# A change to a kernel

A Trainium2 kernel in Tile for eight cores. Each change is traced through the code before it is run; then its result is given, and at the end why.

## The inputs

From the reference program:

~~~python
kernel_name = 'mk_macaron_d1_jaxref_r4_257eb4'
_drawn_inputs = setup_float32
def setup_float32(seed: int=0):
    np.random.seed(seed)
    _w = jnp.asarray
    def _L0_attn_setup():
        import jax, jax.numpy as jnp
        import numpy as np
        MASK_VAL = -1000000000.0
        D_MODEL = 256
        N_HEADS = 16
        key = jax.random.key(0)
        ks = jax.random.split(key, 7)
        b, n, d = (2, 512, D_MODEL)
        def xavier(k, shape):
            fan_in, fan_out = (shape[1], shape[0])
            lim = float(np.sqrt(6.0 / (fan_in + fan_out)))
            return jax.random.uniform(k, shape, jnp.float32, -lim, lim)
        return {'x': jax.random.normal(ks[0], (b, n, d), jnp.float32), 'Wq': xavier(ks[1], (d, d)), 'bq': jnp.zeros((d,), jnp.float32), 'Wkv': xavier(ks[2], (2 * d, d)), 'bkv': jnp.zeros((2 * d,), jnp.float32), 'Wo': xavier(ks[3], (d, d)), 'bo': jnp.zeros((d,), jnp.float32)}
    _L0_attn_in = _L0_attn_setup()
    def _L0_ffn_setup():
        import jax, jax.numpy as jnp
        import numpy as np
        CAPACITY_FACTOR = 1.25
        key = jax.random.key(0)
        ks = jax.random.split(key, 6)
        B, S, H, E = (4, 1024, 256, 8)
        scale = 1.0 / np.sqrt(H)
        return {'tokens': jax.random.normal(ks[0], (B, S, H), dtype=jnp.float32), 'gate_w': jax.random.normal(ks[1], (E, H), dtype=jnp.float32) * scale, 'w1': jax.random.normal(ks[2], (E, H, H), dtype=jnp.float32) * scale, 'b1': jax.random.normal(ks[3], (E, H), dtype=jnp.float32) * 0.01, 'w2': jax.random.normal(ks[4], (E, H, H), dtype=jnp.float32) * scale, 'b2': jax.random.normal(ks[5], (E, H), dtype=jnp.float32) * 0.01}
    _L0_ffn_in = _L0_ffn_setup()
    _d = {'L0_attn_x': _L0_attn_in['x'], 'L0_attn_Wq': _L0_attn_in['Wq'], 'L0_attn_bq': _L0_attn_in['bq'], 'L0_attn_Wkv': _L0_attn_in['Wkv'], 'L0_attn_bkv': _L0_attn_in['bkv'], 'L0_attn_Wo': _L0_attn_in['Wo'], 'L0_attn_bo': _L0_attn_in['bo'], 'L0_ffn_gate_w': _L0_ffn_in['gate_w'], 'L0_ffn_w1': _L0_ffn_in['w1'], 'L0_ffn_b1': _L0_ffn_in['b1'], 'L0_ffn_w2': _L0_ffn_in['w2'], 'L0_ffn_b2': _L0_ffn_in['b2']}
    _x0 = _d['L0_attn_x']
    _d['L0_attn_x'] = jax.random.normal(jax.random.fold_in(jax.random.key(0), 1), (8, 1024, 256), dtype=_x0.dtype)
    del _x0
    return _d
def setup_float32(seed=0):
    import zlib
    import numpy as np
    out = dict(_drawn_inputs(seed))
    spreads = {'L0_attn_bq': (0.0, 0.8), 'L0_attn_bkv': (0.0, 0.1), 'L0_attn_bo': (0.0, 0.1)}
    factors = {}
    for name, (base, spread) in spreads.items():
        noise = np.random.default_rng([zlib.crc32(name.encode()), seed]).standard_normal(out[name].shape)
        drawn = base * np.exp(spread * noise) if base else spread * noise
        out[name] = jnp.asarray(drawn.astype(out[name].dtype))
    for name, factor in factors.items():
        out[name] = (out[name] * factor).astype(out[name].dtype)
    return out
def setup_inputs():
    return {k: jnp.asarray(v).astype(jnp.bfloat16) for k, v in setup_float32(0).items()}
~~~

## The kernel

This version passes the check below.

~~~python
from concourse import mybir, bass
from concourse.masks import make_identity
BF = mybir.dt.bfloat16
F32 = mybir.dt.float32
I32 = mybir.dt.int32
AF = mybir.ActivationFunctionType
ALU = mybir.AluOpType
AX = mybir.AxisListType
RANKS = [list(range(8))]
EPS = 1e-5
CAP = 1280.0
def input_shard_spec():
    return {"L0_attn_x": (("core_a", "core_b", "hbm"), None, None)}
class K:
    pass
def load_all(k):
    nc, c = k.nc, k.const
    ins = k.ins
    x = ins["L0_attn_x"]
    k.xs = [c.tile([128, 2, 256], BF, name=f"xs{u}") for u in range(4)]
    k.wq = c.tile([128, 2, 256], BF, name="wq")
    k.wkv = c.tile([128, 4, 256], BF, name="wkv")
    k.wo = c.tile([128, 2, 256], BF, name="wo")
    k.gate = c.tile([8, 256], BF, name="gate")
    k.brow = c.tile([1, 4, 256], BF, name="brow")
    warm = c.tile([1, 2], F32, name="warm")
    nc.gpsimd.memset(warm[:], 0.0)
    def ldx(u, eng):
        eng.dma_start(out=k.xs[u][:], in_=x[0, 256 * u:256 * u + 256, :].rearrange("(t p) d -> p t d", p=128))
    wkv = ins["L0_attn_Wkv"][:, :].rearrange("(o p) i -> p o i", p=128)
    ldx(0, nc.sync)
    nc.scalar.dma_start(out=k.wq[:], in_=ins["L0_attn_Wq"][:, :].rearrange("(o p) i -> p o i", p=128))
    nc.sync.dma_start(out=k.wkv[:, 0:2], in_=wkv[:, 0:2])
    nc.scalar.dma_start(out=k.brow[:, 0, :], in_=ins["L0_attn_bq"][None, :])
    nc.scalar.dma_start(out=k.brow[:, 1:3, :], in_=ins["L0_attn_bkv"][None, :].rearrange("a (t d) -> a t d", t=2))
    nc.scalar.activation(warm[:], warm[:], AF.Exp)
    ldx(1, nc.sync)
    nc.sync.dma_start(out=k.wkv[:, 2:4], in_=wkv[:, 2:4])
    nc.sync.dma_start(out=k.gate[:], in_=ins["L0_ffn_gate_w"][:, :])
    nc.sync.dma_start(out=k.wo[:], in_=ins["L0_attn_Wo"][:, :].rearrange("(o p) i -> p o i", p=128))
    nc.sync.dma_start(out=k.brow[:, 3, :], in_=ins["L0_attn_bo"][None, :])
    ldx(2, nc.sync)
    ldx(3, nc.sync)
def constants(k):
    nc, c = k.nc, k.const
    k.ident = c.tile([128, 128], BF, name="ident")
    make_identity(nc, k.ident[:])
    k.ones = c.tile([128, 128], BF, name="ones")
    nc.vector.memset(k.ones[:], 1.0)
    k.mhalf = c.tile([128, 2], F32, name="mhalf")
    nc.vector.memset(k.mhalf[:], -0.5)
    k.wqT = c.tile([128, 2, 16, 32], BF, name="wqT")
    k.wkT = c.tile([128, 2, 16, 32], BF, name="wkT")
    nc.vector.memset(k.wqT[:], 0.0)
    nc.vector.memset(k.wkT[:], 0.0)
    k.pad = c.tile([1, 2, 16, 32], BF, name="pad")
    nc.gpsimd.memset(k.pad[:], 0.0)
    nc.gpsimd.memset(k.pad[:, 1, :, 16:17], 1.0)
    k.mask = c.tile([128, 192], BF, name="mask")
    nc.gpsimd.memset(k.mask[:], 1.0)
    for (p0, c0) in ((0, 0), (64, 0), (64, 64), (0, 128)):
        nc.gpsimd.affine_select(out=k.mask[p0:p0 + 64, c0:c0 + 64], in_=k.mask[p0:p0 + 64, c0:c0 + 64],
                                compare_op=ALU.is_ge, fill=0.0, base=0, pattern=[[1, 64]], channel_multiplier=-1)
    k.zer = c.tile([1, 512], BF, name="zer")
    nc.vector.memset(k.zer[:], 0.0)
    k.wvT = c.tile([128, 2, 256], BF, name="wvT")
    k.woT = c.tile([128, 2, 264], BF, name="woT")
    k.wgl = c.tile([128, 2, 8], BF, name="wgl")
    k.cm1 = c.tile([128, 8], F32, name="cm1")
    k.cm2 = c.tile([128, 8], F32, name="cm2")
    nc.vector.memset(k.cm1[:], 0.0)
    nc.vector.memset(k.cm2[:], 0.0)
    k.l1s = c.tile([128, 8, 8], F32, name="l1s")
    k.rstd = c.tile([128, 8], F32, name="rstd")
    k.v, k.vr, k.vz = [], [], []
def make_v(k):
    nc, c = k.nc, k.const
    u = len(k.v)
    v = c.tile([128, 2, 16, 17], BF, name=f"v{u}")
    vr = c.tile([128, 16, 17], BF, name=f"vr{u}")
    vz = c.tile([128, 2, 16, 17], BF, name=f"vz{u}")
    nc.gpsimd.memset(v[:, :, :, 16], 1.0)
    nc.gpsimd.memset(vr[:, :, 16], 1.0)
    nc.gpsimd.memset(vz[64:128, 0], 0.0)
    nc.gpsimd.memset(vz[0:64, 1], 0.0)
    k.v.append(v)
    k.vr.append(vr)
    k.vz.append(vz)
def psA(k, shape=(128, 512), dtype=F32):
    return k.pA.tile(list(shape), dtype, name="A", tag="A")
def psS(k, shape=(128, 2, 512), dtype=F32):
    return k.pS.tile(list(shape), dtype, name="S", tag="S")
def weights_qk(k):
    nc = k.nc
    ps = psS(k, (128, 2, 1024), BF)
    for i, src in enumerate((k.wq, k.wkv)):
        for db in range(2):
            for ob in range(2):
                nc.tensor.transpose(ps[:, i, db * 256 + ob * 128: db * 256 + ob * 128 + 128],
                                    src[:, ob, db * 128:db * 128 + 128], k.ident[:])
        nc.scalar.copy((k.wqT, k.wkT)[i][:, :, :, 0:16], ps[:, i, 0:512].rearrange("p (d h j) -> p d h j", d=2, h=16))
    nc.gpsimd.tensor_copy(k.pad[:, :, :, 0:16], k.brow[:, 0:2, :].rearrange("a t (h j) -> a t h j", h=16))
    pb = psA(k)
    for i in range(2):
        for g in range(4):
            nc.tensor.matmul(pb[:, i * 4 + g:i * 4 + g + 1], k.pad[:, i, 4 * g:4 * g + 4, :].rearrange("a h j -> a (h j)"),
                             k.ones[0:1, 0:1], start=True, stop=True)
    k.bqk = k.const.tile([128, 8], F32, name="bqk")
    nc.scalar.copy(k.bqk[:], pb[:, 0:8])
def weights_v(k):
    nc = k.nc
    ps = psA(k, (128, 1024), BF)
    for db in range(2):
        for ob in range(2):
            nc.tensor.transpose(ps[:, db * 256 + ob * 128: db * 256 + ob * 128 + 128],
                                k.wkv[:, 2 + ob, db * 128:db * 128 + 128], k.ident[:])
    nc.vector.tensor_copy(k.wvT[:], ps[:, 0:512].rearrange("p (d o) -> p d o", d=2))
def weights_rest(k):
    nc, c = k.nc, k.const
    gf = c.tile([8, 256], F32, name="gf")
    gm = c.tile([8, 1], F32, name="gm")
    nc.vector.tensor_reduce(out=gm[:], in_=k.gate[:], op=ALU.add, axis=AX.X)
    nc.vector.tensor_scalar(out=gm[:], in0=gm[:], scalar1=1.0 / 256.0, scalar2=None, op0=ALU.mult)
    nc.vector.tensor_scalar(out=gf[:], in0=k.gate[:], scalar1=gm[:, 0:1], scalar2=None, op0=ALU.subtract)
    ghl = c.tile([8, 2, 256], BF, name="ghl")
    nc.vector.tensor_copy(ghl[:, 0, :], gf[:])
    nc.vector.tensor_sub(ghl[:, 1, :], gf[:], ghl[:, 0, :])
    pg = psA(k, (128, 1024), BF)
    for i in range(2):
        for db in range(2):
            nc.tensor.transpose(pg[:, (i * 2 + db) * 8:(i * 2 + db) * 8 + 8], ghl[:, i, db * 128:db * 128 + 128], k.ident[0:8, 0:8])
    k.gT = c.tile([128, 2, 2, 8], BF, name="gT")
    nc.vector.tensor_copy(k.gT[:].rearrange("p a b e -> p (a b e)"), pg[:, 0:32])
def weights_out(k):
    nc, c = k.nc, k.const
    ps = psA(k, (128, 1024), BF)
    for fb in range(2):
        for ob in range(2):
            nc.tensor.transpose(ps[:, fb * 256 + ob * 128: fb * 256 + ob * 128 + 128],
                                k.wo[:, ob, fb * 128:fb * 128 + 128], k.ident[:])
    nc.vector.tensor_copy(k.woT[:, :, 0:256], ps[:, 0:512].rearrange("p (f o) -> p f o", f=2))
    pw = psA(k)
    for fb in range(2):
        n = 0
        for ob in range(2):
            for i in range(2):
                nc.tensor.matmul(pw[:, fb * 8:fb * 8 + 8], k.wo[:, ob, fb * 128:fb * 128 + 128], k.gT[:, i, ob, :],
                                 start=(n == 0), stop=(n == 3))
                n += 1
    for i in range(2):
        for b in range(2):
            nc.tensor.matmul(pw[:, 16 + i * 2 + b:17 + i * 2 + b], k.brow[:, 2 + i, b * 128:b * 128 + 128], k.ones[0:1, 0:1],
                             start=True, stop=True)
    wgf = c.tile([128, 2, 8], F32, name="wgf")
    bcol = c.tile([128, 4], BF, name="bcol")
    nc.vector.tensor_copy(wgf[:].rearrange("p a e -> p (a e)"), pw[:, 0:16])
    nc.vector.tensor_copy(bcol[:], pw[:, 16:20])
    nc.vector.tensor_copy(k.woT[:, :, 256:264], wgf[:])
    nc.vector.tensor_sub(k.wgl[:], wgf[:], k.woT[:, :, 256:264])
    pc = psA(k)
    nc.tensor.matmul(pc[0:1, 0:256], k.ones[0:1, 0:1], k.brow[:, 3, :], start=True, stop=False)
    nc.tensor.matmul(pc[0:1, 256:264], bcol[:, 2:3], k.gT[:, 0, 0, :], start=False, stop=False)
    nc.tensor.matmul(pc[0:1, 256:264], bcol[:, 3:4], k.gT[:, 0, 1, :], start=False, stop=False)
    nc.tensor.matmul(pc[0:1, 256:264], bcol[:, 2:3], k.gT[:, 1, 0, :], start=False, stop=False)
    nc.tensor.matmul(pc[0:1, 256:264], bcol[:, 3:4], k.gT[:, 1, 1, :], start=False, stop=False)
    for fb in range(2):
        nc.tensor.matmul(pc[0:1, 256:264], bcol[:, fb:fb + 1], k.wgl[:, fb, :], start=False, stop=False)
        nc.tensor.matmul(pc[0:1, 0:264], bcol[:, fb:fb + 1], k.woT[:, fb, :], start=False, stop=(fb == 1))
    cf = c.tile([1, 264], F32, name="cf")
    k.crow = c.tile([1, 2, 264], BF, name="crow")
    nc.vector.tensor_copy(cf[:], pc[0:1, 0:264])
    nc.vector.tensor_copy(k.crow[:, 0, :], cf[:])
    nc.vector.tensor_sub(k.crow[:, 1, :], cf[:], k.crow[:, 0, :])
def ln_pair(k, u, ps_tile):
    nc, w = k.nc, k.work
    xs = k.xs[u]
    mv = w.tile([128, 2, 2], F32, name="mv")
    ve = w.tile([128, 2], F32, name="ve")
    for t in range(2):
        st = w.tile([128, 6], F32, name="st")
        nc.vector.bn_stats(out=st[:], in_=xs[:, t, :])
        nc.vector.bn_aggr(out=mv[:, t, :], in_=st[:])
    nc.vector.tensor_scalar(out=ve[:], in0=mv[:, :, 1], scalar1=EPS, scalar2=None, op0=ALU.add)
    rstd = k.rstd[:, 2 * u:2 * u + 2]
    nc.gpsimd.tensor_tensor(out=rstd, in0=ve[:], in1=k.mhalf[:], op=ALU.pow)
    xn = w.tile([128, 2, 256], BF, name="xn")
    for t in range(2):
        nc.vector.tensor_scalar(out=xn[:, t, :], in0=xs[:, t, :], scalar1=mv[:, t, 0:1], scalar2=k.rstd[:, 2 * u + t:2 * u + t + 1],
                                op0=ALU.subtract, op1=ALU.mult)
    std = k.const.tile([128, 2], F32, name=f"std{u}")
    nc.vector.tensor_mul(std[:], ve[:], rstd)
    for t in range(2):
        for db in range(2):
            nc.tensor.transpose(ps_tile[:, db * 256 + t * 128:db * 256 + t * 128 + 128], xn[:, t, db * 128:db * 128 + 128], k.ident[:])
    xT = k.const.tile([128, 2, 256], BF, name=f"xT{u}")
    nc.vector.tensor_copy(xT[:], ps_tile[:, 0:512].rearrange("p (d n) -> p d n", d=2))
    return xT, std
def qk_proj(k, u, xT, wT, bcol, name, get, act=False):
    nc = k.nc
    dst = k.const.tile([128, 4, 256], BF, name=f"{name}{u}")
    for half in range(2):
        ps = get(half)
        for gi in range(2):
            g = half * 2 + gi
            for db in range(2):
                nc.tensor.matmul(ps[:, gi * 256:gi * 256 + 256], wT[:, db, 4 * g:4 * g + 4, :].rearrange("p h j -> p (h j)"),
                                 xT[:, db, :], start=(db == 0), stop=(db == 1))
            if act:
                nc.scalar.activation(dst[:, g, :], ps[:, gi * 256:gi * 256 + 256], AF.Identity, bias=k.bqk[:, bcol + g:bcol + g + 1])
        if not act:
            nc.vector.tensor_tensor(out=dst[:, 2 * half:2 * half + 2, :], in0=ps[:, 0:512].rearrange("p (g n) -> p g n", g=2),
                                    in1=k.bqk[:, bcol + 2 * half:bcol + 2 * half + 2].unsqueeze(2).to_broadcast([128, 2, 256]), op=ALU.add)
    return dst
def v_proj(k, u, xT):
    nc = k.nc
    make_v(k)
    v, vr, vz = k.v[u], k.vr[u], k.vz[u]
    ps = psA(k)
    for t in range(2):
        for db in range(2):
            nc.tensor.matmul(ps[:, t * 256:t * 256 + 256], xT[:, db, t * 128:t * 128 + 128], k.wvT[:, db, :],
                             start=(db == 0), stop=(db == 1))
    nc.vector.tensor_copy(v[:, :, :, 0:16], ps[:, 0:512].rearrange("p (t h j) -> p t h j", t=2, h=16))
    ps = psA(k)
    for half in range(2):
        src = 128 + 64 * (1 - half)
        for db in range(2):
            nc.tensor.matmul(ps[64 * half:64 * half + 64, 0:256], xT[:, db, src:src + 64], k.wvT[:, db, :],
                             start=(db == 0), stop=(db == 1))
    nc.vector.tensor_copy(vr[:, :, 0:16], ps[:, 0:256].rearrange("p (h j) -> p h j", h=16))
    nc.gpsimd.tensor_copy(vz[0:64, 0], v[0:64, 0])
    nc.gpsimd.tensor_copy(vz[64:128, 1], vr[64:128])
def gate1(k, u, xT, std, ps):
    nc, w = k.nc, k.work
    for t in range(2):
        n = 0
        for db in range(2):
            for i in range(2):
                nc.tensor.matmul(ps[:, 8 * t:8 * t + 8], xT[:, db, t * 128:t * 128 + 128], k.gT[:, i, db, :],
                                 start=(n == 0), stop=(n == 3))
                n += 1
    lg = w.tile([128, 2, 8], F32, name="lg")
    nc.vector.tensor_copy(lg[:].rearrange("p t e -> p (t e)"), ps[:, 0:16])
    for t in range(2):
        m8 = w.tile([128, 8], F32, name="m8")
        nc.vector.max(out=m8[:], in_=lg[:, t, :])
        nc.vector.scalar_tensor_tensor(out=k.cm1[:], in0=lg[:, t, :], scalar=m8[:, 1:2], in1=k.cm1[:], op0=ALU.is_ge, op1=ALU.add)
        nc.vector.tensor_scalar(out=k.l1s[:, 2 * u + t, :], in0=lg[:, t, :], scalar1=std[:, t:t + 1], scalar2=None, op0=ALU.mult)
def project_x(k, u):
    px = psA(k, (128, 1024), BF)
    k.xT.append(ln_pair(k, u, px))
def project_qk(k, u):
    xT = k.xT[u][0]
    if u == 0:
        sq, sk = psS(k), psS(k)
        k.qT.append(qk_proj(k, u, xT, k.wqT, 0, "qT", lambda h: sq[:, h, :]))
        k.kT.append(qk_proj(k, u, xT, k.wkT, 4, "kT", lambda h: sk[:, h, :], act=True))
    else:
        k.qT.append(qk_proj(k, u, xT, k.wqT, 0, "qT", lambda h: psA(k)))
        k.kT.append(qk_proj(k, u, xT, k.wkT, 4, "kT", lambda h: psA(k)))
def project_v(k, u):
    v_proj(k, u, k.xT[u][0])
def project_g(k, u):
    xT, std = k.xT[u]
    gate1(k, u, xT, std, psA(k))
def full_banks(t):
    per_r = []
    for r in range(4):
        blocks = [(4 * g + r, kt) for g in range(4) for kt in range(t)]
        per_r.append([blocks[i:i + 4] for i in range(0, len(blocks), 4)])
    return [("full", t, per_r[r][i]) for i in range(t) for r in range(4)]
def diag_banks(u):
    return [("diag", u, (8 * gg + r, 8 * gg + 4 + r)) for gg in range(2) for r in range(4)]
def emit_scores(k, kind, banks):
    nc = k.nc
    S = psS(k)
    todo = [[] for _ in banks]
    for b, (_, idx, blocks) in enumerate(banks):
        if kind == "full":
            t = idx
            for c, (h, kt) in enumerate(blocks):
                g, r = h // 4, h % 4
                todo[b].append((S[:, b, c * 128:c * 128 + 128],
                                k.kT[kt // 2][32 * r:32 * r + 32, g, (kt % 2) * 128:(kt % 2) * 128 + 128],
                                k.qT[t // 2][32 * r:32 * r + 32, g, (t % 2) * 128:(t % 2) * 128 + 128]))
        else:
            u = idx
            for c, h in enumerate(blocks):
                g, r = h // 4, h % 4
                o = c * 192
                kT, qT = k.kT[u], k.qT[u]
                rr = slice(32 * r, 32 * r + 32)
                for (p0, co, kc, qc, n) in ((0, 0, 0, 0, 128), (64, 0, 128, 128, 64), (64, 64, 64, 64, 64),
                                            (0, 128, 192, 192, 64), (64, 128, 128, 192, 64)):
                    todo[b].append((S[p0:p0 + 64, b, o + co:o + co + n], kT[rr, g, kc:kc + 64], qT[rr, g, qc:qc + n]))
    for i in range(max(len(x) for x in todo)):
        for x in todo:
            if i < len(x):
                nc.tensor.matmul(x[i][0], x[i][1], x[i][2], start=True, stop=True)
    nb = len(banks)
    width = 512 if kind == "full" else 384
    P = k.pp.tile([128, 2, 512], BF, name="P", tag="P")
    nc.scalar.activation(P[:, 0:nb, 0:width], S[:, 0:nb, 0:width], AF.Exp, scale=0.25)
    if kind == "diag":
        pv = P[:, 0:nb, 0:384].rearrange("p b (c n) -> p b c n", c=2)
        nc.vector.tensor_tensor(out=pv, in0=pv, in1=k.mask[:].unsqueeze(1).unsqueeze(1).to_broadcast([128, nb, 2, 192]), op=ALU.mult)
    return P
def get_acc(k, t):
    if t not in k.acc:
        a = psA(k)
        k.acc[t] = a
        k.nc.tensor.matmul(a[:, 0:272], k.zer[:, 0:128], k.zer[:, 0:272], start=True, stop=False, skip_group_check=True)
    return k.acc[t]
def emit_pv(k, kind, banks, P):
    nc = k.nc
    for b, (_, idx, blocks) in enumerate(banks):
        if kind == "full":
            acc = get_acc(k, idx)
            for c, (h, kt) in enumerate(blocks):
                nc.tensor.matmul(acc[:, 17 * h:17 * h + 17], P[:, b, c * 128:c * 128 + 128], k.v[kt // 2][:, kt % 2, h, :],
                                 start=False, stop=False, skip_group_check=True)
        else:
            u = idx
            a0, a1 = get_acc(k, 2 * u), get_acc(k, 2 * u + 1)
            for c, h in enumerate(blocks):
                o = c * 192
                hs = slice(17 * h, 17 * h + 17)
                nc.tensor.matmul(a0[0:64, hs], P[:, b, o:o + 64], k.vz[u][:, 0, h, :], start=False, stop=False, skip_group_check=True)
                nc.tensor.matmul(a1[0:64, hs], P[:, b, o:o + 64], k.vz[u][:, 1, h, :], start=False, stop=False, skip_group_check=True)
                nc.tensor.matmul(a0[64:128, hs], P[:, b, o + 64:o + 128], k.v[u][:, 0, h, :], start=False, stop=False, skip_group_check=True)
                nc.tensor.matmul(a1[64:128, hs], P[:, b, o + 128:o + 192], k.vr[u][:, h, :], start=False, stop=False, skip_group_check=True)
def finish_tile(k, t):
    nc, w = k.nc, k.work
    acc = k.acc.pop(t)
    av = acc[:, 0:272].rearrange("p (h j) -> p h j", h=16)
    rs = w.tile([128, 16], F32, name="rs")
    nc.vector.reciprocal(rs[:], av[:, :, 16])
    on = w.tile([128, 16, 16], BF, name="on")
    nc.vector.tensor_tensor(out=on[:], in0=av[:, :, 0:16], in1=rs[:].unsqueeze(2).to_broadcast([128, 16, 16]), op=ALU.mult)
    pt = psA(k, (128, 1024), BF)
    of = on[:].rearrange("p h j -> p (h j)")
    for fb in range(2):
        nc.tensor.transpose(pt[:, fb * 128:fb * 128 + 128], of[:, fb * 128:fb * 128 + 128], k.ident[:])
    oT = w.tile([128, 2, 128], BF, name="oT")
    nc.vector.tensor_copy(oT[:].rearrange("p a n -> p (a n)"), pt[:, 0:256])
    pj = psA(k)
    nc.tensor.matmul(pj[:, 0:264], k.ones[0:1, :], k.crow[:, 0, :], start=True, stop=False)
    nc.tensor.matmul(pj[:, 0:264], k.ones[0:1, :], k.crow[:, 1, :], start=False, stop=False)
    for fb in range(2):
        nc.tensor.matmul(pj[:, 256:264], oT[:, fb, :], k.wgl[:, fb, :], start=False, stop=False, skip_group_check=True)
    for fb in range(2):
        nc.tensor.matmul(pj[:, 0:264], oT[:, fb, :], k.woT[:, fb, :], start=False, stop=(fb == 1))
    xo = k.const.tile([128, 256], BF, name=f"xo{t}")
    nc.vector.tensor_tensor(out=xo[:], in0=pj[:, 0:256], in1=k.xs[t // 2][:, t % 2, :], op=ALU.add)
    lg = w.tile([128, 8], F32, name="lg2")
    nc.vector.tensor_tensor(out=lg[:], in0=pj[:, 256:264], in1=k.l1s[:, t, :], op=ALU.add)
    m8 = w.tile([128, 8], F32, name="m8")
    nc.vector.max(out=m8[:], in_=lg[:])
    nc.vector.scalar_tensor_tensor(out=k.cm2[:], in0=lg[:], scalar=m8[:, 1:2], in1=k.cm2[:], op0=ALU.is_ge, op1=ALU.add)
    ball = k.ball[t]
    cc = k.cc
    inc = cc.remote_dma_broadcast_einops(ball[:], xo[:], remote_sem=cc.sems[t], repeat="R p f -> S p R f")
    cc.wait_inc(cc.sems[t], inc, acquire=[ball[:]])
    nc.sync.dma_start(out=k.out[:, t * 128:t * 128 + 128, :].rearrange("r p d -> p r d"), in_=ball[:])
def attention(k):
    seq = []
    for u in range(4):
        seq.append(("full", full_banks(2 * u)))
        seq.append(("diag", diag_banks(u)))
        seq.append(("full", full_banks(2 * u + 1)))
    runs = []
    for kind, banks in seq:
        if runs and kind == "full" and runs[-1][0] == "full":
            runs[-1][1].extend(banks)
        else:
            runs.append([kind, list(banks)])
    sets = []
    for kind, banks in runs:
        for i in range(0, len(banks), 2):
            sets.append((kind, banks[i:i + 2]))
    last_of, first_q = {}, {}
    for i, (kind, banks) in enumerate(sets):
        for b in banks:
            for t in ((b[1],) if kind == "full" else (2 * b[1], 2 * b[1] + 1)):
                last_of[t] = i
                first_q.setdefault(t // 2, i)
    hooks = {}
    def at(i, f):
        hooks.setdefault(i, []).append(f)
    at(0, lambda: weights_v(k))
    at(0, lambda: project_x(k, 1))
    at(0, lambda: project_qk(k, 1))
    at(0, lambda: project_v(k, 0))
    at(3, lambda: weights_rest(k))
    at(3, lambda: project_g(k, 0))
    at(3, lambda: weights_out(k))
    at(5, lambda: project_v(k, 1))
    at(6, lambda: project_g(k, 1))
    for u in (2, 3):
        n = first_q[u]
        at(n - 10, lambda u=u: project_x(k, u))
        at(n - 8, lambda u=u: project_qk(k, u))
        at(n - 3, lambda u=u: project_v(k, u))
        at(n - 1, lambda u=u: project_g(k, u))
    pend = []
    def drain_one():
        i, kind, banks, P = pend.pop(0)
        emit_pv(k, kind, banks, P)
        for t in sorted(last_of):
            if last_of[t] == i:
                finish_tile(k, t)
    for i, (kind, banks) in enumerate(sets):
        P = emit_scores(k, kind, banks)
        pend.append((i, kind, banks, P))
        for f in hooks.get(i, ()):
            f()
        while len(pend) > (5 if i < 6 else 3):
            drain_one()
    while pend:
        drain_one()
def kernel(tc, ins, outs):
    nc = tc.nc
    k = K()
    k.nc, k.tc, k.ins, k.out = nc, tc, ins, outs[0]
    k.qT, k.kT, k.acc, k.xT = [], [], {}, []
    with tc.sbuf_pool(name="const", bufs=1) as k.const, tc.sbuf_pool(name="work", bufs=3) as k.work, \
            tc.sbuf_pool(name="pp", bufs=16) as k.pp, \
            tc.psum_pool(name="pS", bufs=3) as k.pS, tc.psum_pool(name="pA", bufs=2) as k.pA:
        load_all(k)
        constants(k)
        k.ball = [k.const.tile([128, 8, 256], BF, name=f"ball{t}") for t in range(8)]
        with tc.collective(replica_groups=RANKS, shared_outs=[b[:] for b in k.ball], sems=8) as k.cc:
            project_x(k, 0)
            weights_qk(k)
            project_qk(k, 0)
            attention(k)
~~~

## The check

Each version is built for the chip and then run in the instruction-level simulator with its race detector on. The run must end, and the outputs must be finite and agree with the reference within bounds. A version can fail by a data race, a semaphore race, a deadlock, NaN or inf, wrong values, a read of memory that it has not written, or a refusal by the build. The simulator fills memory that was never written with NaN and refuses most reads of bytes that still belong to an earlier tile. Tile gives a tile its slot at its first write; tiles of one tag take their slots in the order in which the code first writes them, while other ready work may be reordered; a deadlock over slots is found when the kernel is built.

## Change 1, to the kernel above

~~~diff
--- before.py
+++ after.py
@@ -13,20 +13,23 @@
     return {"L0_attn_x": (("core_a", "core_b", "hbm"), None, None)}
 class K:
     pass
+CHUNKS = [[0], [1], [2, 3], [4, 5], [6, 7]]
+CH = {t: (c, i) for c, ts in enumerate(CHUNKS) for i, t in enumerate(ts)}
 def load_all(k):
     nc, c = k.nc, k.const
     ins = k.ins
     x = ins["L0_attn_x"]
-    k.xs = [c.tile([128, 2, 256], BF, name=f"xs{u}") for u in range(4)]
+    k.xs = [c.tile([128, len(ts), 256], BF, name=f"xs{i}") for i, ts in enumerate(CHUNKS)]
     k.wq = c.tile([128, 2, 256], BF, name="wq")
     k.wkv = c.tile([128, 4, 256], BF, name="wkv")
     k.wo = c.tile([128, 2, 256], BF, name="wo")
     k.gate = c.tile([8, 256], BF, name="gate")
     k.brow = c.tile([1, 4, 256], BF, name="brow")
     warm = c.tile([1, 2], F32, name="warm")
-    nc.gpsimd.memset(warm[:], 0.0)
-    def ldx(u, eng):
-        eng.dma_start(out=k.xs[u][:], in_=x[0, 256 * u:256 * u + 256, :].rearrange("(t p) d -> p t d", p=128))
+    nc.vector.memset(warm[:], 0.0)
+    def ldx(i, eng):
+        a, b = 128 * CHUNKS[i][0], 128 * CHUNKS[i][-1] + 128
+        eng.dma_start(out=k.xs[i][:], in_=x[0, a:b, :].rearrange("(t p) d -> p t d", p=128))
     wkv = ins["L0_attn_Wkv"][:, :].rearrange("(o p) i -> p o i", p=128)
     ldx(0, nc.sync)
     nc.scalar.dma_start(out=k.wq[:], in_=ins["L0_attn_Wq"][:, :].rearrange("(o p) i -> p o i", p=128))
@@ -35,12 +38,13 @@
     nc.scalar.dma_start(out=k.brow[:, 1:3, :], in_=ins["L0_attn_bkv"][None, :].rearrange("a (t d) -> a t d", t=2))
     nc.scalar.activation(warm[:], warm[:], AF.Exp)
     ldx(1, nc.sync)
+    ldx(2, nc.sync)
     nc.sync.dma_start(out=k.wkv[:, 2:4], in_=wkv[:, 2:4])
     nc.sync.dma_start(out=k.gate[:], in_=ins["L0_ffn_gate_w"][:, :])
     nc.sync.dma_start(out=k.wo[:], in_=ins["L0_attn_Wo"][:, :].rearrange("(o p) i -> p o i", p=128))
     nc.sync.dma_start(out=k.brow[:, 3, :], in_=ins["L0_attn_bo"][None, :])
-    ldx(2, nc.sync)
     ldx(3, nc.sync)
+    ldx(4, nc.sync)
 def constants(k):
     nc, c = k.nc, k.const
     k.ident = c.tile([128, 128], BF, name="ident")
@@ -72,20 +76,6 @@
     nc.vector.memset(k.cm2[:], 0.0)
     k.l1s = c.tile([128, 8, 8], F32, name="l1s")
     k.rstd = c.tile([128, 8], F32, name="rstd")
-    k.v, k.vr, k.vz = [], [], []
-def make_v(k):
-    nc, c = k.nc, k.const
-    u = len(k.v)
-    v = c.tile([128, 2, 16, 17], BF, name=f"v{u}")
-    vr = c.tile([128, 16, 17], BF, name=f"vr{u}")
-    vz = c.tile([128, 2, 16, 17], BF, name=f"vz{u}")
-    nc.gpsimd.memset(v[:, :, :, 16], 1.0)
-    nc.gpsimd.memset(vr[:, :, 16], 1.0)
-    nc.gpsimd.memset(vz[64:128, 0], 0.0)
-    nc.gpsimd.memset(vz[0:64, 1], 0.0)
-    k.v.append(v)
-    k.vr.append(vr)
-    k.vz.append(vz)
 def psA(k, shape=(128, 512), dtype=F32):
     return k.pA.tile(list(shape), dtype, name="A", tag="A")
 def psS(k, shape=(128, 2, 512), dtype=F32):
@@ -171,128 +161,145 @@
     nc.vector.tensor_copy(cf[:], pc[0:1, 0:264])
     nc.vector.tensor_copy(k.crow[:, 0, :], cf[:])
     nc.vector.tensor_sub(k.crow[:, 1, :], cf[:], k.crow[:, 0, :])
-def ln_pair(k, u, ps_tile):
+def ln_stats(k, c):
     nc, w = k.nc, k.work
-    xs = k.xs[u]
-    mv = w.tile([128, 2, 2], F32, name="mv")
-    ve = w.tile([128, 2], F32, name="ve")
-    for t in range(2):
+    n = len(CHUNKS[c])
+    xs = k.xs[c]
+    t0 = CHUNKS[c][0]
+    mv = k.const.tile([128, n, 2], F32, name=f"mv{c}")
+    ve = k.const.tile([128, n], F32, name=f"ve{c}")
+    for t in range(n):
         st = w.tile([128, 6], F32, name="st")
         nc.vector.bn_stats(out=st[:], in_=xs[:, t, :])
         nc.vector.bn_aggr(out=mv[:, t, :], in_=st[:])
     nc.vector.tensor_scalar(out=ve[:], in0=mv[:, :, 1], scalar1=EPS, scalar2=None, op0=ALU.add)
-    rstd = k.rstd[:, 2 * u:2 * u + 2]
-    nc.gpsimd.tensor_tensor(out=rstd, in0=ve[:], in1=k.mhalf[:], op=ALU.pow)
-    xn = w.tile([128, 2, 256], BF, name="xn")
-    for t in range(2):
-        nc.vector.tensor_scalar(out=xn[:, t, :], in0=xs[:, t, :], scalar1=mv[:, t, 0:1], scalar2=k.rstd[:, 2 * u + t:2 * u + t + 1],
+    rstd = k.rstd[:, t0:t0 + n]
+    nc.gpsimd.tensor_tensor(out=rstd, in0=ve[:], in1=k.mhalf[:, 0:n], op=ALU.pow)
+    xn = k.const.tile([128, n, 256], BF, name=f"xn{c}")
+    for t in range(n):
+        nc.vector.tensor_scalar(out=xn[:, t, :], in0=xs[:, t, :], scalar1=mv[:, t, 0:1], scalar2=k.rstd[:, t0 + t:t0 + t + 1],
                                 op0=ALU.subtract, op1=ALU.mult)
-    std = k.const.tile([128, 2], F32, name=f"std{u}")
-    nc.vector.tensor_mul(std[:], ve[:], rstd)
-    for t in range(2):
-        for db in range(2):
-            nc.tensor.transpose(ps_tile[:, db * 256 + t * 128:db * 256 + t * 128 + 128], xn[:, t, db * 128:db * 128 + 128], k.ident[:])
-    xT = k.const.tile([128, 2, 256], BF, name=f"xT{u}")
-    nc.vector.tensor_copy(xT[:], ps_tile[:, 0:512].rearrange("p (d n) -> p d n", d=2))
-    return xT, std
-def qk_proj(k, u, xT, wT, bcol, name, get, act=False):
-    nc = k.nc
-    dst = k.const.tile([128, 4, 256], BF, name=f"{name}{u}")
-    for half in range(2):
-        ps = get(half)
-        for gi in range(2):
-            g = half * 2 + gi
-            for db in range(2):
-                nc.tensor.matmul(ps[:, gi * 256:gi * 256 + 256], wT[:, db, 4 * g:4 * g + 4, :].rearrange("p h j -> p (h j)"),
-                                 xT[:, db, :], start=(db == 0), stop=(db == 1))
-            if act:
-                nc.scalar.activation(dst[:, g, :], ps[:, gi * 256:gi * 256 + 256], AF.Identity, bias=k.bqk[:, bcol + g:bcol + g + 1])
-        if not act:
-            nc.vector.tensor_tensor(out=dst[:, 2 * half:2 * half + 2, :], in0=ps[:, 0:512].rearrange("p (g n) -> p g n", g=2),
-                                    in1=k.bqk[:, bcol + 2 * half:bcol + 2 * half + 2].unsqueeze(2).to_broadcast([128, 2, 256]), op=ALU.add)
-    return dst
-def v_proj(k, u, xT):
-    nc = k.nc
-    make_v(k)
-    v, vr, vz = k.v[u], k.vr[u], k.vz[u]
+    k.xn[c], k.ve[c] = xn, ve
+def xn_transpose(k, c, px):
+    nc = k.nc
+    n = len(CHUNKS[c])
+    xn = k.xn[c]
+    for t in range(n):
+        for db in range(2):
+            nc.tensor.transpose(px[:, db * 128 * n + t * 128:db * 128 * n + t * 128 + 128], xn[:, t, db * 128:db * 128 + 128], k.ident[:])
+    xT = k.const.tile([128, 2, 128 * n], BF, name=f"xT{c}")
+    nc.vector.tensor_copy(xT[:], px[:, 0:256 * n].rearrange("p (d n) -> p d n", d=2))
+    k.xT[c] = xT
+def qk_part(k, c, which, ps, g0, ng, act=False):
+    nc = k.nc
+    m = 128 * len(CHUNKS[c])
+    store, wT, name = ((k.qT, k.wqT, "qT"), (k.kT, k.wkT, "kT"))[which]
+    if c not in store:
+        store[c] = k.const.tile([128, 4, m], BF, name=f"{name}{c}")
+    dst = store[c]
+    for gi in range(ng):
+        g = g0 + gi
+        for db in range(2):
+            nc.tensor.matmul(ps[:, gi * m:gi * m + m], wT[:, db, 4 * g:4 * g + 4, :].rearrange("p h j -> p (h j)"),
+                             k.xT[c][:, db, :], start=(db == 0), stop=(db == 1))
+        if act:
+            nc.scalar.activation(dst[:, g, :], ps[:, gi * m:gi * m + m], AF.Identity, bias=k.bqk[:, 4 * which + g:4 * which + g + 1])
+    if not act:
+        b = 4 * which + g0
+        nc.vector.tensor_tensor(out=dst[:, g0:g0 + ng, :], in0=ps[:, 0:ng * m].rearrange("p (g n) -> p g n", g=ng),
+                                in1=k.bqk[:, b:b + ng].unsqueeze(2).to_broadcast([128, ng, m]), op=ALU.add)
+def v_proj(k, c):
+    nc, cp = k.nc, k.const
+    n = len(CHUNKS[c])
+    xT = k.xT[c]
+    v = cp.tile([128, n, 8, 2, 17], BF, name=f"v{c}")
+    vr = cp.tile([128, n, 8, 17], BF, name=f"vr{c}")
+    vz = cp.tile([128, n, 8, 2, 17], BF, name=f"vz{c}")
+    k.v[c], k.vr[c], k.vz[c] = v, vr, vz
+    nc.gpsimd.memset(v[:, :, :, :, 16], 1.0)
+    nc.gpsimd.memset(vr[:, :, :, 16], 1.0)
+    nc.gpsimd.memset(vz[64:128, :, :, 0, :], 0.0)
+    nc.gpsimd.memset(vz[0:64, :, :, 1, :], 0.0)
     ps = psA(k)
-    for t in range(2):
+    for t in range(n):
         for db in range(2):
             nc.tensor.matmul(ps[:, t * 256:t * 256 + 256], xT[:, db, t * 128:t * 128 + 128], k.wvT[:, db, :],
                              start=(db == 0), stop=(db == 1))
-    nc.vector.tensor_copy(v[:, :, :, 0:16], ps[:, 0:512].rearrange("p (t h j) -> p t h j", t=2, h=16))
+    for t in range(n):
+        nc.vector.tensor_copy(v[:, t, :, :, 0:16], ps[:, t * 256:t * 256 + 256].rearrange("p (s q j) -> p q s j", s=2, q=8))
+def vr_proj(k, c):
+    nc = k.nc
+    n = len(CHUNKS[c])
+    xT = k.xT[c]
+    v, vr, vz = k.v[c], k.vr[c], k.vz[c]
     ps = psA(k)
-    for half in range(2):
-        src = 128 + 64 * (1 - half)
-        for db in range(2):
-            nc.tensor.matmul(ps[64 * half:64 * half + 64, 0:256], xT[:, db, src:src + 64], k.wvT[:, db, :],
-                             start=(db == 0), stop=(db == 1))
-    nc.vector.tensor_copy(vr[:, :, 0:16], ps[:, 0:256].rearrange("p (h j) -> p h j", h=16))
-    nc.gpsimd.tensor_copy(vz[0:64, 0], v[0:64, 0])
-    nc.gpsimd.tensor_copy(vz[64:128, 1], vr[64:128])
-def gate1(k, u, xT, std, ps):
+    for t in range(n):
+        for half in range(2):
+            src = t * 128 + 64 * (1 - half)
+            for db in range(2):
+                nc.tensor.matmul(ps[64 * half:64 * half + 64, t * 128:t * 128 + 128], xT[:, db, src:src + 64], k.wvT[:, db, 128:256],
+                                 start=(db == 0), stop=(db == 1))
+    nc.vector.tensor_copy(vr[:, :, :, 0:16], ps[:, 0:n * 128].rearrange("p (t q j) -> p t q j", t=n, q=8))
+    nc.gpsimd.tensor_copy(vz[0:64, :, :, 0, :], v[0:64, :, :, 0, :])
+    nc.gpsimd.tensor_copy(vz[64:128, :, :, 1, :], vr[64:128])
+def gate1(k, c):
     nc, w = k.nc, k.work
-    for t in range(2):
-        n = 0
+    xT = k.xT[c]
+    ps = psA(k)
+    ts = CHUNKS[c]
+    std = w.tile([128, 2], F32, name="std")
+    nc.vector.tensor_mul(std[:, 0:len(ts)], k.ve[c][:], k.rstd[:, ts[0]:ts[-1] + 1])
+    for t in range(len(ts)):
+        m = 0
         for db in range(2):
             for i in range(2):
                 nc.tensor.matmul(ps[:, 8 * t:8 * t + 8], xT[:, db, t * 128:t * 128 + 128], k.gT[:, i, db, :],
-                                 start=(n == 0), stop=(n == 3))
-                n += 1
+                                 start=(m == 0), stop=(m == 3))
+                m += 1
     lg = w.tile([128, 2, 8], F32, name="lg")
-    nc.vector.tensor_copy(lg[:].rearrange("p t e -> p (t e)"), ps[:, 0:16])
-    for t in range(2):
+    nc.vector.tensor_copy(lg[:, 0:len(ts)].rearrange("p t e -> p (t e)"), ps[:, 0:8 * len(ts)])
+    for t in range(len(ts)):
         m8 = w.tile([128, 8], F32, name="m8")
         nc.vector.max(out=m8[:], in_=lg[:, t, :])
         nc.vector.scalar_tensor_tensor(out=k.cm1[:], in0=lg[:, t, :], scalar=m8[:, 1:2], in1=k.cm1[:], op0=ALU.is_ge, op1=ALU.add)
-        nc.vector.tensor_scalar(out=k.l1s[:, 2 * u + t, :], in0=lg[:, t, :], scalar1=std[:, t:t + 1], scalar2=None, op0=ALU.mult)
-def project_x(k, u):
-    px = psA(k, (128, 1024), BF)
-    k.xT.append(ln_pair(k, u, px))
-def project_qk(k, u):
-    xT = k.xT[u][0]
-    if u == 0:
-        sq, sk = psS(k), psS(k)
-        k.qT.append(qk_proj(k, u, xT, k.wqT, 0, "qT", lambda h: sq[:, h, :]))
-        k.kT.append(qk_proj(k, u, xT, k.wkT, 4, "kT", lambda h: sk[:, h, :], act=True))
-    else:
-        k.qT.append(qk_proj(k, u, xT, k.wqT, 0, "qT", lambda h: psA(k)))
-        k.kT.append(qk_proj(k, u, xT, k.wkT, 4, "kT", lambda h: psA(k)))
-def project_v(k, u):
-    v_proj(k, u, k.xT[u][0])
-def project_g(k, u):
-    xT, std = k.xT[u]
-    gate1(k, u, xT, std, psA(k))
+        nc.vector.tensor_scalar(out=k.l1s[:, ts[t], :], in0=lg[:, t, :], scalar1=std[:, t:t + 1], scalar2=None, op0=ALU.mult)
+def qT_of(k, t, h):
+    g, r = h // 4, h % 4
+    c, i = CH[t]
+    return k.qT[c][32 * r:32 * r + 32, g, 128 * i:128 * i + 128]
+def kT_of(k, t, h):
+    g, r = h // 4, h % 4
+    c, i = CH[t]
+    return k.kT[c][32 * r:32 * r + 32, g, 128 * i:128 * i + 128]
 def full_banks(t):
     per_r = []
     for r in range(4):
         blocks = [(4 * g + r, kt) for g in range(4) for kt in range(t)]
         per_r.append([blocks[i:i + 4] for i in range(0, len(blocks), 4)])
     return [("full", t, per_r[r][i]) for i in range(t) for r in range(4)]
-def diag_banks(u):
-    return [("diag", u, (8 * gg + r, 8 * gg + 4 + r)) for gg in range(2) for r in range(4)]
-def emit_scores(k, kind, banks):
+def diag_banks(t):
+    return [("diag", t, (r, 4 + r)) for r in range(4)]
+def make_sets():
+    sets = []
+    for t in range(8):
+        for banks in (full_banks(t), diag_banks(t)):
+            for i in range(0, len(banks), 2):
+                sets.append((t, banks[0][0], banks[i:i + 2]))
+    return sets
+def emit_scores(k, t, kind, banks):
     nc = k.nc
     S = psS(k)
     todo = [[] for _ in banks]
-    for b, (_, idx, blocks) in enumerate(banks):
+    for b, (_, _, blocks) in enumerate(banks):
         if kind == "full":
-            t = idx
             for c, (h, kt) in enumerate(blocks):
-                g, r = h // 4, h % 4
-                todo[b].append((S[:, b, c * 128:c * 128 + 128],
-                                k.kT[kt // 2][32 * r:32 * r + 32, g, (kt % 2) * 128:(kt % 2) * 128 + 128],
-                                k.qT[t // 2][32 * r:32 * r + 32, g, (t % 2) * 128:(t % 2) * 128 + 128]))
+                todo[b].append((S[:, b, c * 128:c * 128 + 128], kT_of(k, kt, h), qT_of(k, t, h)))
         else:
-            u = idx
-            for c, h in enumerate(blocks):
-                g, r = h // 4, h % 4
+            for c, q in enumerate(blocks):
                 o = c * 192
-                kT, qT = k.kT[u], k.qT[u]
-                rr = slice(32 * r, 32 * r + 32)
-                for (p0, co, kc, qc, n) in ((0, 0, 0, 0, 128), (64, 0, 128, 128, 64), (64, 64, 64, 64, 64),
-                                            (0, 128, 192, 192, 64), (64, 128, 128, 192, 64)):
-                    todo[b].append((S[p0:p0 + 64, b, o + co:o + co + n], kT[rr, g, kc:kc + 64], qT[rr, g, qc:qc + n]))
+                for (p0, co, h, kc, qc, n) in ((0, 0, q, 0, 0, 128), (64, 64, q, 64, 64, 64), (64, 0, q + 8, 0, 0, 64),
+                                               (0, 128, q + 8, 64, 64, 64), (64, 128, q + 8, 0, 64, 64)):
+                    todo[b].append((S[p0:p0 + 64, b, o + co:o + co + n], kT_of(k, t, h)[:, kc:kc + 64], qT_of(k, t, h)[:, qc:qc + n]))
     for i in range(max(len(x) for x in todo)):
         for x in todo:
             if i < len(x):
@@ -311,38 +318,46 @@
         k.acc[t] = a
         k.nc.tensor.matmul(a[:, 0:272], k.zer[:, 0:128], k.zer[:, 0:272], start=True, stop=False, skip_group_check=True)
     return k.acc[t]
-def emit_pv(k, kind, banks, P):
-    nc = k.nc
-    for b, (_, idx, blocks) in enumerate(banks):
+def emit_pv(k, t, kind, banks, P):
+    nc = k.nc
+    acc = get_acc(k, t)
+    def mm(out, lhsT, rhs):
+        nc.tensor.matmul(out, lhsT, rhs, start=False, stop=False, skip_group_check=True)
+    for b, (_, _, blocks) in enumerate(banks):
         if kind == "full":
-            acc = get_acc(k, idx)
             for c, (h, kt) in enumerate(blocks):
-                nc.tensor.matmul(acc[:, 17 * h:17 * h + 17], P[:, b, c * 128:c * 128 + 128], k.v[kt // 2][:, kt % 2, h, :],
-                                 start=False, stop=False, skip_group_check=True)
+                cc, i = CH[kt]
+                o = 34 * (h % 8) + 17 * (h // 8)
+                mm(acc[:, o:o + 17], P[:, b, c * 128:c * 128 + 128], k.v[cc][:, i, h % 8, h // 8, :])
         else:
-            u = idx
-            a0, a1 = get_acc(k, 2 * u), get_acc(k, 2 * u + 1)
-            for c, h in enumerate(blocks):
+            cc, i = CH[t]
+            for c, q in enumerate(blocks):
                 o = c * 192
-                hs = slice(17 * h, 17 * h + 17)
-                nc.tensor.matmul(a0[0:64, hs], P[:, b, o:o + 64], k.vz[u][:, 0, h, :], start=False, stop=False, skip_group_check=True)
-                nc.tensor.matmul(a1[0:64, hs], P[:, b, o:o + 64], k.vz[u][:, 1, h, :], start=False, stop=False, skip_group_check=True)
-                nc.tensor.matmul(a0[64:128, hs], P[:, b, o + 64:o + 128], k.v[u][:, 0, h, :], start=False, stop=False, skip_group_check=True)
-                nc.tensor.matmul(a1[64:128, hs], P[:, b, o + 128:o + 192], k.vr[u][:, h, :], start=False, stop=False, skip_group_check=True)
-def finish_tile(k, t):
+                mm(acc[0:64, 34 * q:34 * q + 34], P[:, b, o:o + 64], k.vz[cc][:, i, q].rearrange("p s j -> p (s j)"))
+                mm(acc[64:128, 34 * q:34 * q + 17], P[:, b, o + 64:o + 128], k.v[cc][:, i, q, 0, :])
+                mm(acc[64:128, 34 * q + 17:34 * q + 34], P[:, b, o + 128:o + 192], k.vr[cc][:, i, q, :])
+def finish_norm(k, t):
     nc, w = k.nc, k.work
     acc = k.acc.pop(t)
-    av = acc[:, 0:272].rearrange("p (h j) -> p h j", h=16)
-    rs = w.tile([128, 16], F32, name="rs")
-    nc.vector.reciprocal(rs[:], av[:, :, 16])
-    on = w.tile([128, 16, 16], BF, name="on")
-    nc.vector.tensor_tensor(out=on[:], in0=av[:, :, 0:16], in1=rs[:].unsqueeze(2).to_broadcast([128, 16, 16]), op=ALU.mult)
+    av = acc[:, 0:272].rearrange("p (q s j) -> p q s j", q=8, s=2)
+    rs = w.tile([128, 8, 2], F32, name="rs")
+    nc.vector.reciprocal(rs[:], av[:, :, :, 16])
+    on = w.tile([128, 2, 8, 16], BF, name="on")
+    nc.vector.tensor_tensor(out=on[:].rearrange("p s q j -> p q s j"), in0=av[:, :, :, 0:16],
+                            in1=rs[:].unsqueeze(3).to_broadcast([128, 8, 2, 16]), op=ALU.mult)
+    k.on[t] = on
+def finish_T(k, t):
+    nc, w = k.nc, k.work
+    of = k.on.pop(t)
     pt = psA(k, (128, 1024), BF)
-    of = on[:].rearrange("p h j -> p (h j)")
-    for fb in range(2):
-        nc.tensor.transpose(pt[:, fb * 128:fb * 128 + 128], of[:, fb * 128:fb * 128 + 128], k.ident[:])
+    for fb in range(2):
+        nc.tensor.transpose(pt[:, fb * 128:fb * 128 + 128], of[:, fb].rearrange("p q j -> p (q j)"), k.ident[:])
     oT = w.tile([128, 2, 128], BF, name="oT")
     nc.vector.tensor_copy(oT[:].rearrange("p a n -> p (a n)"), pt[:, 0:256])
+    k.oT[t] = oT
+def finish_out(k, t):
+    nc, w = k.nc, k.work
+    oT = k.oT.pop(t)
     pj = psA(k)
     nc.tensor.matmul(pj[:, 0:264], k.ones[0:1, :], k.crow[:, 0, :], start=True, stop=False)
     nc.tensor.matmul(pj[:, 0:264], k.ones[0:1, :], k.crow[:, 1, :], start=False, stop=False)
@@ -350,8 +365,9 @@
         nc.tensor.matmul(pj[:, 256:264], oT[:, fb, :], k.wgl[:, fb, :], start=False, stop=False, skip_group_check=True)
     for fb in range(2):
         nc.tensor.matmul(pj[:, 0:264], oT[:, fb, :], k.woT[:, fb, :], start=False, stop=(fb == 1))
+    c, i = CH[t]
     xo = k.const.tile([128, 256], BF, name=f"xo{t}")
-    nc.vector.tensor_tensor(out=xo[:], in0=pj[:, 0:256], in1=k.xs[t // 2][:, t % 2, :], op=ALU.add)
+    nc.vector.tensor_tensor(out=xo[:], in0=pj[:, 0:256], in1=k.xs[c][:, i, :], op=ALU.add)
     lg = w.tile([128, 8], F32, name="lg2")
     nc.vector.tensor_tensor(out=lg[:], in0=pj[:, 256:264], in1=k.l1s[:, t, :], op=ALU.add)
     m8 = w.tile([128, 8], F32, name="m8")
@@ -363,74 +379,81 @@
     cc.wait_inc(cc.sems[t], inc, acquire=[ball[:]])
     nc.sync.dma_start(out=k.out[:, t * 128:t * 128 + 128, :].rearrange("r p d -> p r d"), in_=ball[:])
 def attention(k):
-    seq = []
-    for u in range(4):
-        seq.append(("full", full_banks(2 * u)))
-        seq.append(("diag", diag_banks(u)))
-        seq.append(("full", full_banks(2 * u + 1)))
-    runs = []
-    for kind, banks in seq:
-        if runs and kind == "full" and runs[-1][0] == "full":
-            runs[-1][1].extend(banks)
-        else:
-            runs.append([kind, list(banks)])
-    sets = []
-    for kind, banks in runs:
-        for i in range(0, len(banks), 2):
-            sets.append((kind, banks[i:i + 2]))
-    last_of, first_q = {}, {}
-    for i, (kind, banks) in enumerate(sets):
-        for b in banks:
-            for t in ((b[1],) if kind == "full" else (2 * b[1], 2 * b[1] + 1)):
-                last_of[t] = i
-                first_q.setdefault(t // 2, i)
-    hooks = {}
-    def at(i, f):
-        hooks.setdefault(i, []).append(f)
-    at(0, lambda: weights_v(k))
-    at(0, lambda: project_x(k, 1))
-    at(0, lambda: project_qk(k, 1))
-    at(0, lambda: project_v(k, 0))
-    at(3, lambda: weights_rest(k))
-    at(3, lambda: project_g(k, 0))
-    at(3, lambda: weights_out(k))
-    at(5, lambda: project_v(k, 1))
-    at(6, lambda: project_g(k, 1))
-    for u in (2, 3):
-        n = first_q[u]
-        at(n - 10, lambda u=u: project_x(k, u))
-        at(n - 8, lambda u=u: project_qk(k, u))
-        at(n - 3, lambda u=u: project_v(k, u))
-        at(n - 1, lambda u=u: project_g(k, u))
-    pend = []
-    def drain_one():
-        i, kind, banks, P = pend.pop(0)
-        emit_pv(k, kind, banks, P)
-        for t in sorted(last_of):
-            if last_of[t] == i:
-                finish_tile(k, t)
-    for i, (kind, banks) in enumerate(sets):
-        P = emit_scores(k, kind, banks)
-        pend.append((i, kind, banks, P))
-        for f in hooks.get(i, ()):
+    sets = make_sets()
+    jobs = {}
+    def at(i, f, *a, **kw):
+        jobs.setdefault(i, []).append(lambda: f(*a, **kw))
+    def tr(c):
+        xn_transpose(k, c, psA(k, (128, 1024), BF))
+    def qk(c, which, half):
+        qk_part(k, c, which, psA(k), 2 * half, 2)
+    at(0, ln_stats, k, 2)
+    at(0, weights_v, k)
+    at(0, v_proj, k, 0)
+    at(0, vr_proj, k, 0)
+    at(1, tr, 2)
+    at(1, v_proj, k, 1)
+    at(2, qk, 2, 0, 0)
+    at(2, vr_proj, k, 1)
+    at(3, qk, 2, 0, 1)
+    at(4, qk, 2, 1, 0)
+    at(5, qk, 2, 1, 1)
+    at(5, weights_rest, k)
+    at(6, weights_out, k)
+    at(7, v_proj, k, 2)
+    at(8, vr_proj, k, 2)
+    at(9, gate1, k, 0)
+    at(9, gate1, k, 1)
+    at(11, gate1, k, 2)
+    for c, n in ((3, 20), (4, 42)):
+        at(n - 10, ln_stats, k, c)
+        at(n - 7, tr, c)
+        at(n - 6, qk, c, 0, 0)
+        at(n - 4, qk, c, 0, 1)
+        at(n - 1, qk, c, 1, 0)
+        at(n + 1, qk, c, 1, 1)
+        at(n + 3, v_proj, k, c)
+        at(n + 4, vr_proj, k, c)
+        at(n + 6, gate1, k, c)
+    LAG = 3
+    for t in range(8):
+        end = (t + 1) * (t + 2) - 1 + LAG
+        at(end, finish_norm, k, t)
+        at(end + 2, finish_T, k, t)
+        at(end + 3, finish_out, k, t)
+    pend = {}
+    i = 0
+    while i < len(sets) or any(j >= i for j in jobs):
+        if i < len(sets):
+            pend[i] = emit_scores(k, *sets[i])
+        if i - LAG in pend:
+            emit_pv(k, *sets[i - LAG], pend.pop(i - LAG))
+        for f in jobs.get(i, ()):
             f()
-        while len(pend) > (5 if i < 6 else 3):
-            drain_one()
-    while pend:
-        drain_one()
+        i += 1
 def kernel(tc, ins, outs):
     nc = tc.nc
     k = K()
     k.nc, k.tc, k.ins, k.out = nc, tc, ins, outs[0]
-    k.qT, k.kT, k.acc, k.xT = [], [], {}, []
+    k.qT, k.kT, k.acc, k.xT, k.xn, k.ve, k.v, k.vr, k.vz, k.on, k.oT = [{} for _ in range(11)]
+    ET = mybir.EngineType
     with tc.sbuf_pool(name="const", bufs=1) as k.const, tc.sbuf_pool(name="work", bufs=3) as k.work, \
-            tc.sbuf_pool(name="pp", bufs=16) as k.pp, \
+            tc.sbuf_pool(name="pp", bufs=8) as k.pp, \
             tc.psum_pool(name="pS", bufs=3) as k.pS, tc.psum_pool(name="pA", bufs=2) as k.pA:
         load_all(k)
         constants(k)
         k.ball = [k.const.tile([128, 8, 256], BF, name=f"ball{t}") for t in range(8)]
-        with tc.collective(replica_groups=RANKS, shared_outs=[b[:] for b in k.ball], sems=8) as k.cc:
-            project_x(k, 0)
+        with tc.collective(replica_groups=RANKS, shared_outs=[b[:] for b in k.ball], sems=8) as k.cc, \
+                tc.manual_schedule(engines={ET.PE, ET.Activation}):
+            ln_stats(k, 0)
             weights_qk(k)
-            project_qk(k, 0)
+            xn_transpose(k, 0, psA(k, (128, 1024), BF))
+            s0 = psS(k)
+            qk_part(k, 0, 0, s0[:, 0, :], 0, 4)
+            qk_part(k, 0, 1, s0[:, 1, :], 0, 4, act=True)
+            ln_stats(k, 1)
+            xn_transpose(k, 1, psA(k, (128, 1024), BF))
+            s1 = psS(k)
+            qk_part(k, 1, 0, s1[:, 0, :], 0, 4)
+            qk_part(k, 1, 1, s1[:, 1, :], 0, 4)
             attention(k)
~~~

### Trace

1. The diff, in order.
- `CHUNKS`/`CH`: tiles 0 and 1 become chunks of one, then three pairs. `k.xs` and its loads go from 4 to 5, and `warm` is zeroed on VectorE.
- `make_v` is removed; its tiles are now built in `v_proj`.
- `ln_pair` splits into `ln_stats` and `xn_transpose`; `mv`, `ve`, `xn` become const tiles per chunk.
- `qk_part`, `v_proj`, `vr_proj`, `gate1` are indexed by chunk. The head order of v is now (q, s), with h = 8s + q.
- `diag_banks(t)` works per tile and pairs heads q and q+8; `emit_scores` and `emit_pv` follow.
- `finish_tile` splits into `finish_norm`, `finish_T`, `finish_out`.
- `attention` becomes a timetable of jobs by set index with `LAG = 3`.
- `kernel`: `pp` has 8 buffers instead of 16, PE and Activation get a manual schedule, and tag S holds `s0`, `s1`.

2. Loads. `ldx(2)` has a=256, b=512 and fills `xs2` [128,2,256]; `ldx(4)` covers 768 to 1024. All 1024 rows are covered once. The memset of `warm` precedes the Exp, and Tile orders that read after the write. Closed.

3. `ln_stats` for n=1: `k.mhalf[:, 0:1]` matches `ve` [128,1], and `rstd[:, t0:t0+1]` is its own column. Each `rstd` column that xn takes is written by the pow just before. Transposes for n=1 land at db*128, and the copy reads `px[:, 0:256]`, exactly what was written. For n=2 the offsets are db*256 + t*128 and the copy reads 512. Closed.

4. `qk_part` at start: m=128, ng=4 fills 512 fp32 columns, one bank, in `s0[:, 0, :]`; k uses `s0[:, 1, :]`. Later chunks have m=256, ng=2, again 512 columns. The bias column is 4*which+g0, matching the eight columns of `bqk`. `weights_qk` runs before the first call, so `wqT`, `wkT`, `bqk` exist. Closed.

5. Does the mask suit the new diagonal layout? Mask triangles sit at (0,0), (64,0), (64,64), (0,128). Rows 0–63: columns 0–63 hold head q, keys 0–63, queries 0–63 (triangle); 64–127 hold queries 64–127 (full); 128–191 hold head q+8, keys 64–127, queries 64–127 (triangle). Rows 64–127: columns 0–63 hold q+8, keys and queries 0–63 (triangle); 64–127 hold q, keys and queries 64–127 (triangle); 128–191 hold q+8, keys 0–63, queries 64–127 (full). All six agree.

6. Row tiles: the Trainium skill's PSUM page warns that different row tiles must not write one bank at once. Heads q and q+8 have the same h % 4, and so do the heads of q=r and 4+r, so one bank sees one row strip; the two banks of a set carry different strips. Closed by `(r, 4 + r)`.

7. `emit_pv`, diagonal. Columns 0–63 of P mix q (rows 0–63) and q+8 (rows 64–127). `vz` slot 0 has v on rows 0–63 and zero below; slot 1 has zero above and `vr[64:128]`, which is half=1, src = t*128, keys 0–63 of heads 8–15. Right. Columns 128–191 use `vr`: half 0 has keys 64–127, half 1 keys 0–63, matching step 5. The ones columns are set by the memsets. Accumulator offsets 34q+17s end at 272, the zeroed width. `finish_norm` regroups to (s, q), so `of[:, fb]` is heads 8fb to 8fb+7, the order `woT` expects.

8. Set counts: tile t has 4t full banks, thus 2t sets, plus 2 diagonal sets. The total through t is (t+1)(t+2), so the last set of t is (t+1)(t+2)-1, and its PV is emitted at `end`. For t=0: sets 0–1, end=4. For t=1: sets 2–5, end=8. For t=7: last set 71, end=74.

9. Tag A with 2 slots under PE order. At i=4 the accumulator of tile 0 is live, `qk(2,1,0)` takes the other slot, then `finish_norm` reads the accumulator; the accumulator of tile 1 is first written at i=5. So one accumulator and one temporary are live at a time. In `weights_out` ps, pw and pc follow each other, each released by VectorE copies needing no later PE work. No cycle is seen. Tag P holds about four live sets of 8.

10. Are Q, K, V ready? Tile 2 starts at set 6; its q is made at 2–3, k at 4–5. Its diagonal PV comes at 13, and v2 is made at 7–8. Chunk 3: n=20, q at 14 and 16, k at 19 and 21, first diagonal set 28, v at 23–24. Chunk 4: n=42, q at 36 and 38, k at 41 and 43, diagonal at 54. For tile 0, v0 is made at i=0 and PV comes at i=3. All ready.

11. What does `finish_out` read, and is it ready? It reads `crow`, `wgl`, `woT`, `xs`, and `k.l1s[:, t, :]`. `weights_out` is at 6. For t=0, `at(end + 3, finish_out, k, t)` gives 4+3 = 7. The only writer of `l1s` is `gate1`: `nc.vector.tensor_scalar(out=k.l1s[:, ts[t], :], ...)`. The timetable has `at(9, gate1, k, 0)`. So at i=7 `nc.vector.tensor_tensor(out=lg[:], in0=pj[:, 256:264], in1=k.l1s[:, t, :], op=ALU.add)` is traced two trips before the write.

12. Could something else have filled those bytes? `constants` memsets `cm1` and `cm2`, but `k.l1s = c.tile([128, 8, 8], F32, name="l1s")` has no memset. No earlier `gate1` exists: the first is i=9. Dependencies are taken in traced order, so the later write is a write after the read and cannot supply it. The tile has not even had its first write, so it has no slot yet. In the earlier code `project_g(k, 0)` came at set 3, ahead of the first finish.

13. Other tiles. t=1: finish_out at 11, gate1(1) at 9. t=2: end=14, out at 17, gate1(2) at 11. t=4: end=32, out at 35, gate1(3) at 26. t=6: end=58, out at 61, gate1(4) at 48. Only tile 0 is early.

14. Does it matter that `cm2` feeds no output? The value goes to `lg2`, `max` and `cm2`, none of which reaches `k.out`, so output values would not show it. The read itself is still issued, on every schedule, of bytes the kernel has not written; nothing printed removes it.

15. Weighing: the layout, mask, slot and readiness checks close. The single fault is tile 0's read of `l1s` at trip 7 before `gate1` at trip 9, certain in every order. It should be met as an unwritten read; a NaN report on the intermediate is the nearest alternative. The forecast is a failure by a read of memory never written.

Verdict before the run: it reads memory that it has not written, or goes out of bounds (chance of passing: 4 in 100).

### Result

The version read memory that it had not written, or went out of bounds.

~~~text
concourse.bass_interp.WorkerFailure: Worker process crashed during simulation: 1 (exit code 1), 2 (exit code 1), 3 (exit code 1), 4 (exit code 1), 5 (exit code 1), 6 (exit code 1), 7 (exit code 1), 8 (exit code 1)
Worker 1 raised RuntimeError: Attempt to read data for sbuf tensor l1s_166 (id: 30) accessed memory that's uninitialized
(The other workers' errors are in this exception's `raised`, and on stderr.)
~~~

## Trying a fix

Step 11 found this fault: `l1s_166` in worker 1's message is the tile `l1s`, read by `finish_out` for tile 0 at trip 7. The repair is to trace `gate1` for chunk 0 after `weights_rest` at trip 5 and before that read; no other chunk needs moving.

~~~diff
--- before.py
+++ after.py
@@ -403,5 +403,5 @@
     at(7, v_proj, k, 2)
     at(8, vr_proj, k, 2)
-    at(9, gate1, k, 0)
+    at(7, gate1, k, 0)
     at(9, gate1, k, 1)
     at(11, gate1, k, 2)
~~~

At trip 7 the jobs now run `v_proj` of chunk 2, `gate1` of chunk 0, then `finish_out` of tile 0, so column 0 of `l1s` is written first; `gT` exists from trip 5. Tag A holds the accumulator of tile 1 and one temporary at a time, each released by VectorE reads, so a slot deadlock is unlikely. A fault hidden behind the crash remains the main risk. Chance of passing: 88 in 100.

The patched version passed the check.

The run confirms that `gate1` of chunk 0 at trip 7, traced ahead of `finish_out` of tile 0, removes the fault and that no second one stops this check; the patched version was not run on a chip. It cures the fault. Given up is the later place of four small matmuls in the manual PE order. Trip 6 would also serve by the code, since `weights_rest` makes `gT` at trip 5.

## Why change 1 failed

The deciding rule is the check's: a VectorE read of memory never written is refused, whether or not its result reaches the output. Tile takes dependencies from the traced order. Before the change, `at(3, lambda: project_g(k, 0))` protected the read, because tile 0 finished at set 6.

On a chip (not run) the add would take leftover bytes. By the code they reach only `lg2`, `m8` and `cm2`, never `k.out`, so the output would not change.

The trace in hindsight. The forecast was right. Steps 11 to 13 decided it, by the order of reader and writer, the lack of another writer, and the limit to tile 0. Recounted, these hold.

Step 12's "so it has no slot yet" left open whether the build would accept the program; the result settles that it built and that the simulator stopped on the read. Step 15's NaN alternative is settled too. The patched version, which differs in one line, supports the closures on layout, slots and readiness in steps 2 to 10. No second fault was named, and none showed.

To carry over. When a change replaces call order by a timetable of trip numbers, compute for every tile the trip of each reader and of the write that fills the bytes it reads, and their order when the two share a trip. Include buffers such as `l1s` whose result never reaches the output, since the simulator still refuses the read.
